# A change to a kernel

A Trainium2 kernel in raw Bass. Each change is traced through the code before it is run; then its result is given, and at the end why.

## The inputs

From the reference program:

~~~python
kernel_name = 'mk_conv_attn_hybrid_d2_conv_nchw128_r2_a4537f'
~~~

The reference program's inputs, by name, type and shape:

~~~text
x: float32 [4, 64, 32, 32]
L0_conv_ln1_w: float32 [64]
L0_conv_ln1_b: float32 [64]
L0_conv_qkv_w: float32 [192, 64]
L0_conv_proj_w: float32 [64, 64]
L0_conv_proj_b: float32 [64]
L0_conv_ln2_w: float32 [64]
L0_conv_ln2_b: float32 [64]
L0_conv_fc1_w: float32 [128, 64]
L0_conv_fc1_b: float32 [128]
L0_conv_fc2_w: float32 [64, 128]
L0_conv_fc2_b: float32 [64]
L1_attn_Wq: float32 [512, 64]
L1_attn_Wk: float32 [512, 64]
L1_attn_Wv: float32 [512, 64]
L1_attn_Wu: float32 [64, 512]
L1_attn_bu: float32 [64]
L1_ffn_W: float32 [64, 64]
L1_ffn_V: float32 [64, 64]
L1_ffn_gamma: float32 [64]
L1_ffn_beta: float32 [64]
~~~

## The kernel

This version passes the check below. Parts that the changes do not touch are left out, as marked.

~~~python
from contextlib import ExitStack
import concourse.bass as bass
from concourse import mybir
F32 = mybir.dt.float32
BF16 = mybir.dt.bfloat16
I32 = mybir.dt.int32
ALU = mybir.AluOpType
ACT = mybir.ActivationFunctionType
AX_X = mybir.AxisListType.X
P = 128
B, C, N = 4, 64, 1024
HALF = N // 2
H0 = 4
HD = C // H0
HP = P // H0
KT = N // P
PARTS = 3
RUNS = (((0, 0), (1, 1)), ((0, 1), (0, 2)), ((1, 0), (2, 0)))
TERMS = sum(len(r) for r in RUNS)
KQ = TERMS * HD
QT = KT // 2
ROWS = H0 * QT
PIECES = ROWS * 2
UNITS = KT * 2
H1 = 8
W = 32
TQ = 4
TG = HALF // TQ
NG = P // (H1 * TQ)
GU = TG // NG
GK = W + TQ
BLOCKS = HALF // W
BK = 2 * W
BQ = H1 * W
PAD = W - 1
XW = HALF + W
WX_PARTS = B + 1
STAGES = 4
TOKS = 2
PAIRS = BLOCKS // 2
PPS = PAIRS // STAGES
PPT = PAIRS // TOKS
UPS = GU // STAGES
UPB = UPS // 2
RC = HALF // STAGES
GSEL = 2
UPG = GU // GSEL
UQ = NG * TQ
M1_ROWS = GSEL * PARTS * UPG
MASKED = -1e30
L = 8
CH = HALF // L
RUNNERS = 2
BR = B // RUNNERS
COLS = BR * CH
PASSES = 2
WARM = 1 + (PASSES - 1) * L
NORM_CUTS = (0, 1, 3, L - 1, L)
ALL_PASSES = 2 * CH
START_TOL = 2.0 ** -18
GRAM_LIMIT = 4.0
VECTORS = ["ln1_w", "ln1_b", "proj_b", "ln2_w", "ln2_b", "fc1_b", "fc2_b", "attn_b", "gamma", "beta"]
FIRST = {"mean_c": P, "center": P, "vectors": len(VECTORS)}
SECOND = {"wq": P, "wk": P, "wv": P}
HEADS = {"wk_heads": P, "wq_heads": P}
REST = {"ident": P, "mean_all": P, "shift_half": P, "den_select": P, "window_mask": UPB * 2 * GK + P,
        "block_ones": C, "unit_tokens": P, "part_scale": 4, "wproj": C, "wproj_c": P, "wfc1": 2 * P, "wfc2": C, "w_in": P, "v_rec": P}
EARLY = {"w1q": H1 * C, "w1k": H1 * C, "w1v": H1 * C, "w1u": H1 * C, "unit_select": UPG * P}
def layernorm_stages(b, which, i=0):
    return [(n, b, which, i) for n in ("ln_mean", "ln_square", "ln_var", "ln_scale")]
def project_stages(b):
    return [*layernorm_stages(b, 1), ("project", b), ("split", b), ("project_v", b)]
def max_stages(b, half, units, done=0):
    pieces = [("max_piece", b, half, i) for i in range(done, PIECES)]
    per = -(-len(pieces) // (units - 1))
    out = [pieces[i * per:(i + 1) * per] for i in range(units - 1)]
    return out + [[("max_neg", b, half), ("max_rows", b, half), ("max_parts", b, half)]]
def mlp_stages(b):
    return [("den", b), ("den_exp", b), ("o_norm", b, 0), ("o_norm", b, 1), ("proj", b), *layernorm_stages(b, 2), ("fc1", b), ("fc2", b)]
def merged(main, other, start=0):
    room = [ROOM.get(name, 1.0) for name, *_ in other]
    cost = [0.0 if i < start else COST.get(name, 1.0) for i, (name, *_) in enumerate(main)]
    out, done, total, through = [], 0, 0.0, 0.0
    for x, c in zip(main, cost):
        out.append(x)
        through += c
        while done < len(other) and total + room[done] <= sum(room) * through / sum(cost) + 1e-6:
            if not through:
                break
            total += room[done]
            out.append(other[done])
            done += 1
    return out + other[done:]
UNIFY_CUT = 3
MAX_UNITS = 7
VALUES_AFTER = 4
MAX_EARLY = 4
FIRST_GAP = 3
COST = {"scores": 1.71, "values": 1.77, "max_piece": 0.62}
def unify_parts(b):
    return 2 if b == B - 1 else 1
def out_stages(b, i):
    return [*layernorm_stages(b, 4, i), ("wx", b, i)]
def window_stages(b):
    out = [("keys", b), ("round", b)]
    for h in range(H1):
        out.append(("queries", b, h))
        if h:
            out.append(("round_query", b, h - 1))
    out += [("tokens", b, 0), ("round_query", b, H1 - 1)] + [("tokens", b, r) for r in range(1, TOKS)]
    for r in range(STAGES):
        out += [("windows", b, r), ("win_max", b, r)]
    out += [("win_rows", b), ("win_parts", b), ("blk_scores", b, 0)]
    for r in range(STAGES):
        if r + 1 < STAGES:
            out.append(("blk_scores", b, r + 1))
        out += [("blk_den", b, r), ("blk_pv", b, r), ("blk_out", b, r)]
    unify = [[("unify", b, h, i) for h in range(0, H1, 2)] for i in range(unify_parts(b))]
    if len(unify) > 1:
        at = out.index(("blk_out", b, UNIFY_CUT)) + 1
        first = unify[0] + out_stages(b, 0)
        out[at:] = merged(out[at:], first)
    return out + unify[-1]
def rest_stages(b):
    return [*mlp_stages(b), *layernorm_stages(b, 3), *window_stages(b), *out_stages(b, 0)]
def attend_stages(b):
    out = []
    for half in range(2):
        if half == 0:
            ahead = max_stages(b, 1, MAX_UNITS, 0 if b else MAX_EARLY)
        else:
            ahead = max_stages(b + 1, 0, MAX_UNITS) if b + 1 < B else []
        ahead += [[]] * (KT - len(ahead))
        for j in range(KT):
            u = half * KT + j
            pieces = ahead[j]
            for h in range(H0):
                out += [("scores", b, u, h), *pieces[len(pieces) * h // H0:len(pieces) * (h + 1) // H0]]
                if u and h + 1 == VALUES_AFTER:
                    out.append(("values", b, u - 1))
    return out + [("values", b, UNITS - 1)]
ROOM = {"ln_mean": 4.11, "ln_square": 1.1, "ln_var": 2.94, "ln_scale": 1.52, "den": 1.74, "den_exp": 0.55,
        "o_norm": 5.57, "proj": 2.66, "fc1": 4.2, "fc2": 3.08, "keys": 0.9, "round": 1.3, "round_query": 0.64,
        "queries": 1.0, "tokens": 0.22, "windows": 2.36, "win_max": 0.74, "win_rows": 0.69, "win_parts": 3.81,
        "blk_scores": 1.51, "blk_den": 1.0, "blk_pv": 2.57, "blk_out": 1.5, "unify": 0.49, "wx": 1.38}
LAST_CUT = 1
PRODUCTS_AT = 16
def order_of_stages():
    norm, (project, split, project_v) = project_stages(0)[:4], project_stages(0)[4:]
    pieces = [("max_piece", 0, 0, i) for i in range(PIECES)]
    out = [*norm, ("direct", 0), project, *pieces[:H0], split, project_v]
    for i in range(H0, PIECES, H0):
        out += pieces[i:i + H0]
        if i >= PRODUCTS_AT:
            out += [("products", k) for k in range((i - PRODUCTS_AT) // H0 * 2, (i - PRODUCTS_AT) // H0 * 2 + 2)]
    out += [*max_stages(0, 0, 2)[-1], *(("max_piece", 0, 1, i) for i in range(MAX_EARLY))]
    for b in range(B):
        main = attend_stages(b)
        first = project_stages(b + 1) if b < B - 1 else []
        other = rest_stages(b - 1) if b else []
        start = FIRST_GAP * len(first)
        if first:
            main[:start] = [y for i, x in enumerate(main[:start])
                            for y in ([x, first[i // FIRST_GAP]] if i % FIRST_GAP == FIRST_GAP - 1 else [x])]
            start += len(first)
        if b + 1 == B:
            cut = other.index(("blk_scores", b - 1, LAST_CUT))
            end = other.index(("ln_mean", b - 1, 4, 0))
            other, late, norm = other[:cut], other[cut:end], other[end:end + 4]
        out += [*([("masks",)] if b == 1 else []), *merged(main, other, start)]
    early = mlp_stages(B - 1)
    out += merged(late, early)
    for x, y in zip(norm, layernorm_stages(B - 1, 3)):
        out += [x, y]
    return out + [("wx", B - 2, 0), *window_stages(B - 1), *out_stages(B - 1, 1)]
def build(nc, a, out):
    with ExitStack() as ctx:
        def sb(name, shape, dt=F32):
            return ctx.enter_context(nc.sbuf_tensor(name, shape, dt))
        def sem(name):
            return ctx.enter_context(nc.semaphore(name))
        pack = {n: sb("s_" + n, [P, sum(cols.values())]) for n, cols in (("first", FIRST), ("second", SECOND), ("rest", REST))}
        zs = sb("zs", [P, TG * H1 * TQ])
        pack["early"] = zs[:, 0:sum(EARLY.values())]
        x3 = sb("x3", [P, B, HALF])
        pack["heads"] = x3[:, 0, 0:sum(HEADS.values())]
        t = {}
        for which, cols in (("first", FIRST), ("second", SECOND), ("heads", HEADS), ("rest", REST), ("early", EARLY)):
            at = 0
            for n, width in cols.items():
                t[n] = pack[which][:, at:at + width]
                at += width
        v = {n: t["vectors"][:, i:i + 1] for i, n in enumerate(VECTORS)}
        for n in ("w1q", "w1k", "w1v", "w1u"):
            t[n] = t[n].rearrange("p (h m) -> p h m", h=H1)
        t["wfc1"] = t["wfc1"].rearrange("p (a m) -> p a m", a=2)
        t["unit_select"] = t["unit_select"][0:M1_ROWS + UQ, :].rearrange("p (u m) -> p u m", u=UPG)
        v_cross = t["unit_tokens"]
        eps = sb("eps", [P, 1])
        unit_sel = sb("unit_sel", [M1_ROWS + UQ, UPG, P], BF16)
        win_mask = sb("win_mask", [P, UPB * 2 * GK + P], BF16)
        abd = sb("abd", [P, H1, P])
        gbd = sb("gbd", [P, H1, P])
        zeros16 = abd[:, :, :].rearrange("p h m -> p (h m)").bitcast(BF16)
        ones16 = unit_sel[:, :, :].rearrange("p u m -> p (u m)")
        X = sb("X", [P, B, HALF])
        ln_q = sb("ln_q", [P, HALF])
        ln_l = sb("ln_l", [P, HALF])
        ln_r = sb("ln_r", [P, HALF])
        x_ln = sb("x_ln", [P, HALF])
        qk_bias = sb("qk_bias", [P, 2, 2])
        v_bias = sb("v_bias", [P, 1])
        fc1_bias = sb("fc1_bias", [P, 1])
        proj_bias = sb("proj_bias", [P, 1])
        qk_part = sb("qk_part", [P, 2, PARTS, HALF], BF16)
        hi_rows, mid_rows, lo_rows = (qk_part[:, :, r, :] for r in range(PARTS))
        qk_rest = sb("qk_rest", [P, 2, HALF])
        QX_all = [sb(f"QX{i}", [P, 2, H0, HALF], BF16) for i in range(2)]
        KX_all = [sb(f"KX{i}", [P, 2, H0, HALF], BF16) for i in range(2)]
        QX = [x[0:KQ + PARTS, :, :, :] for x in QX_all]
        KX = [x[0:KQ + PARTS, :, :, :] for x in KX_all]
        VT = [sb(f"VT{i}", [P, KT, H0, HP]) for i in range(2)]
# ... lines 223 to 266 left out
        T = ctx.enter_context(nc.psum_tensor("T", [P, 3, 512], F32))
        O = ctx.enter_context(nc.psum_tensor("O", [P, 512], F32))
        R = ctx.enter_context(nc.psum_tensor("R", [P, 4, 512], F32))
        scratch = nc.dram_tensor("qk_scratch", [B, 2, 2, PARTS, HD, H0, HALF], BF16, kind="Internal").ap()
        names = """x0_in first_in second_in heads_in x_in rest_in early_in fills pool_fills unit_sel_done abd_mm gbd_mm abd_done
            ln_ctr ln_sq ln_var ln_log ln_rstd ln_norm
            bias_mm bias_done direct_mm k_direct q_direct fold_mm fold_done qk_mm v_mm qk_hi qk_rst qk_mid qk_lo qk_dram qk_in v_copied
            max_mm max_red negmax negmax_t mx_h mx_r mx_m mx_done shift_in
            st_mm exp_done pv_mm o_copied den_in den_mm den_log rden_done den_prod rden_new o_normed proj_mm x1_done
# ... lines 276 to 283 left out
        def half_rows(h):
            return slice(h * C, (h + 1) * C)
        def block_of(pair, odd):
            return pair // 2 * 4 + pair % 2 + 2 * odd
        def qk_rows(q, half):
            return half_rows(q ^ half)
        def bias_bank(half):
            return (R[:, 3, :], O[:, :])[half]
        timeline = order_of_stages()
        lns = [a for name, *a in timeline if name == "ln_mean"]
        def ln_no(b, which, i=0):
            return lns.index([b, which, i])
        def ln_cols(b, which, i):
            r0, r1 = unify_rounds(b, i) if which == 4 else (0, STAGES)
            return slice(r0 * RC, r1 * RC)
        def ln_in(b, which, i):
            return {1: X[:, b, :], 2: x1[:, :], 3: x2s[b % 2][:, :], 4: x3[:, b, :]}[which][:, ln_cols(b, which, i)]
        def apart(b, which=2):
            return b == B - 1 and which in (2, 3)
        def ln_bufs(b, which, i=0):
            return {n: x[:, ln_cols(b, which, i)] for n, x in (last_ln if apart(b, which) else own_ln).items()}
        def ln_bank(b, which, i, k):
            if apart(b, which):
                bank = T[:, k, :]
            elif which == 4 and i + 1 < unify_parts(b):
                bank = R[:, 3 - k, :]
            elif which == 4 and b == B - 1:
                bank = T[:, k, :]
            else:
                bank = R[:, k, :]
            return bank[:, ln_cols(b, which, i)]
        def chunks(b, i):
            c = ln_cols(b, 4, i)
            return slice(c.start // L, c.stop // L)
        def wx_bank(b, i):
            return R[:, 2 if i + 1 < unify_parts(b) else 1, :][:, ln_cols(b, 4, i)]
        def ln_dst(b, which, i=0):
            if which < 3:
                return x_ln[:, :]
            if which == 3:
                return xn
            return ln_bufs(b, which, i)["ln_d"] if (b, which) == (B - 2, 4) else xh[:, ln_cols(b, which, i)]
        def pair(b):
            return T[:, 0:2, :] if apart(b) else R[:, 0:2, :]
        def single(b):
            return T[:, 2, :] if apart(b) else R[:, 0, :]
        QK_READS = sum(len(r) // len({term[q] for term in r}) for r in RUNS for q in range(2))
        def head_rows(h):
            return slice(h * HP, h * HP + HD)
        def direct_bank(q, half):
            return T[:, 1, :] if q == 0 else (T[:, 0, :], O[:, :])[half]
        def max_place(b, half, i):
            if (b, half) == (0, 0):
                rest, h = divmod(i, H0)
                nt, kh = divmod(rest, 2)
            else:
                h, rest = divmod(i, QT * 2)
                nt, kh = divmod(rest, 2)
            return h, nt, kh
        def v_bank(b):
            return R[:, 2 if b < 2 else 0, :]
        def recip_bufs(b):
            return (last_rlog, last_rden, last_rstep) if apart(b) else (rlog[:, :, :], rden[:, :, :], rstep[:, :, :])
        def dens(b):
            return pair(b) if apart(b) else den_sb[:, :, :]
        def unify_rounds(b, i):
            return (0, STAGES) if unify_parts(b) == 1 else ((0, UNIFY_CUT), (UNIFY_CUT, STAGES))[i]
        def ring_count(name, b, *rest):
            if name == "scores":
                return "exp_done", (b * UNITS + rest[0]) * H0 + rest[1] + 1
            if name == "max_piece":
                return "max_red", (2 * b + rest[0]) * PIECES + rest[1] + 1
            return "mx_r", 2 * b + rest[0] + 1
        banks = [T[:, 0, :], T[:, 1, :], T[:, 2, :], R[:, 3, :], R[:, 0, :], R[:, 1, :], R[:, 2, :]]
        OWN, LENT = (0, 1, 2), (3, 6)
        ring, ring_free, lent_free, norm_free = {}, {}, {}, []
        def plan_ring():
            shared, owner, turn = (*OWN, 3), {}, {}
            for at, (name, b, *rest) in enumerate((*a, None)[:max(2, len(a))] for a in timeline):
# ... lines 363 to 367 left out
                elif item == ("ln_mean", 2, 1, 0):
                    shared = (*OWN, *LENT)
                    norm_free.extend((owner[4], owner[5]))
                elif name == "blk_scores" and rest == [0]:
                    shared, lent_free[b] = OWN, [owner[i] for i in LENT]
                elif name == "blk_den" and rest == [STAGES - 1]:
                    shared = (*OWN, *LENT)
                    for i in LENT:
# ... lines 376 to 381 left out
        def unify_bank(b, i, odd):
            return R[:, (2 if i + 1 < unify_parts(b) else 0) + odd, :]
        def s1_bank(b, r):
            return T[:, 0:2, :] if b == B - 1 and r % 2 else R[:, 2:4, :]
        def den1_bank(b, r):
            return R[:, 0:2, :]
        def pv1_bank(b, r):
            return [T[:, 2, :], O[:, :]] if b == B - 1 else [R[:, 0, :], R[:, 1, :]]
        def win_bank(b, r):
            return R[:, 2:4, :] if b == B - 1 and r % 2 == 0 else R[:, 0:2, :]
        def z_banks(b):
            return 4 if b == B - 1 else 2
        def z_cast_of(h):
            return (z16[:, :, h, :].rearrange("p (i t) q -> p i t q", i=BLOCKS),
                    z[:, :, h, :].rearrange("p i (t q) -> p i t q", q=TQ))
        def z_copies(b, h):
            bank = R[:, h % z_banks(b), :].rearrange("p (i q) -> p i q", q=W)
            if h % 2 == 0:
                return [(z[:, :, h, :], bank)]
            return [(z[half_rows(half), :, h, :], bank[half_rows(1 - half), :, :]) for half in range(2)]
        def rden1(b, r):
            return last_rden if b == B - 1 and r % 2 else rden[:, :, :]
        def rnn_bank(step, i):
            bank = (T[:, 0, :], T[:, 1, :], T[:, 2, :], R[:, 3, :])[2 * i + step % 2]
            return bank[:, 0:COLS].rearrange("p (b c) -> p b c", b=BR)
        own_ln = {"ln_d": den_sb[:, 0, :], "ln_q": ln_q[:, :], "ln_l": ln_l[:, :], "ln_r": ln_r[:, :]}
        def run(stages):
            for name, *args in timeline:
                if name in stages:
                    stages[name](*args)
        block = ctx.enter_context(nc.Block())
        @block.sync
        def _(sp):
            def load_x(b0, b1, signal):
                for half in range(2):
                    sp.dma_start(X[half_rows(half), b0:b1, :],
                                 a["x"][b0:b1, :, half * HALF:(half + 1) * HALF].rearrange("b c n -> c b n")).then_inc(g[signal], 16)
# ... lines 419 to 424 left out
            def relayout(b):
# ... lines 426 to 434 left out
                for run_ in RUNS:
                    for q, dst in enumerate((QX[b % 2], KX[b % 2])):
                        parts = sorted({term[q] for term in run_})
                        p0, n = parts[0], len(parts)
                        for again in range(len(run_) // n):
                            at = row + again * HD
                            sp.dma_start(dst[at:at + n * HD, :, :, :].rearrange("p a h n -> p a (h n)"),
                                         scratch[b, :, q, p0:p0 + n].rearrange("a r d h n -> (r d) a (h n)")
                                         ).then_inc(g["qk_in"], 16)
                    row += len(run_) * HD
            def shift_rows(b, half):
                sp.wait_ge(g["mx_done"], 2 * b + half + 1)
                sp.dma_start(QX[b % 2][KQ:KQ + PARTS, half, :, :].rearrange("p h (t n) -> p (h t) n", n=P),
                             mx_part[:, :]).then_inc(g["shift_in"], 16)
            def spread_den(b, u):
                half, j = divmod(u, KT)
                if j < KT - 1 or apart(b):
                    return
                sp.wait_ge(g["o_copied"], 2 * b + half + 1)
                for h in range(H0):
                    sp.dma_start(den_sb[h * HP:h * HP + HD, half, :], o_sb[h * HP + HD:(h + 1) * HP, half, :]).then_inc(g["den_in"], 16)
            run({"split": relayout, "max_parts": shift_rows, "values": spread_den})
            def store():
                for half in range(2):
                    sp.dma_start(out[:, :, half * HALF:(half + 1) * HALF].rearrange("b c n -> c b n"),
                                 res[half_rows(half), :, :]).then_inc(g["out_done"], 16)
# ... lines 461 to 470 left out
        def _(pool):
# ... lines 472 to 480 left out
            pool.wait_ge(g["pool_fills"], 6)
            def round_query(b, h):
                n = b * H1 + h
                if b == B - 1:
                    if h % 2:
                        return
                    n = b * H1 + h // 2
                pool.wait_ge(g["z_copied"], b * H1 + h + 1)
                if n:
                    pool.wait_ge(g["z_cast"], n)
                if b and h == 0:
                    pool.wait_ge(g["fin_mm"], b)
                nc.gpsimd.tensor_copy(*z_cast_of(h)).then_inc(g["z_cast"], 1)
            def split(b):
                for half in range(2):
                    pool.wait_ge(g["qk_rst"], 2 * b + half + 1)
                    nc.gpsimd.tensor_copy(mid_rows[:, half, :], qk_rest[:, half, :]).then_inc(g["qk_mid"], 1)
                for half in range(2):
                    pool.wait_ge(g["qk_mid"], 2 * b + half + 1)
                    last = nc.gpsimd.tensor_tensor(lo_rows[:, half, :], qk_rest[:, half, :], mid_rows[:, half, :], ALU.subtract)
                last.then_inc(g["qk_lo"], 1)
            run({"round_query": round_query, "split": split})
            pool.wait_ge(g["unit_sel_done"], 1)
            nc.gpsimd.memset(v_cross, 0.0).then_inc(g["cross_zero"], 1)
            pool.wait_ge(g["cross_zero"], 1)
            nc.gpsimd.tensor_copy(v_cross[half_rows(0), half_rows(1)], t["v_rec"][half_rows(0), half_rows(0)]).then_inc(g["cross_done"], 1)
        @block.tensor
        def _(pe):
            mm = nc.tensor.matmul
            def keep_clock(n, src=zeros16, bank=T[:, 2, :]):
                for _ in range(n):
                    mm(bank, src[:, 0:P], src[:, 0:512], start=True, stop=True)
            def in_columns(bank, left, right):
                for j in range(0, P, 32):
                    last = mm(bank[j:j + 32, :], left[:, j:j + 32], right, start=True, stop=True)
                return last
            def ln_mean(b, which, i):
                if which == 1 and b >= 3:
                    pe.wait_ge(g["wx_copied"], b - 2)
                elif which == 1 and b:
                    pe.wait_ge(g["qk_rst"], 2 * b)
                    pe.wait_ge(g["x_in"], 32)
                    if b == 1:
                        pe.wait_ge(g["fold_done"], 3)
                    elif b == 2:
                        for free in norm_free:
                            pe.wait_ge(g[free[0]], free[1])
                elif which == 2:
                    pe.wait_ge(g["x1_done"], b + 1)
                elif which == 3:
                    pe.wait_ge(g["x2_done"], b + 1)
                elif which == 4:
                    pe.wait_ge(g["x3_done"], b + 1 + i)
                in_columns(ln_bank(b, which, i, 0), t["center"], ln_in(b, which, i)).then_inc(g["ln_ctr"], 1)
            def ln_var(b, which, i):
                if which == 1 and b < 1:
                    keep_clock(2)
                pe.wait_ge(g["ln_sq"], ln_no(b, which, i) + 1)
                in_columns(ln_bank(b, which, i, 1), t["mean_c"], ln_bufs(b, which, i)["ln_q"]).then_inc(g["ln_var"], 1)
            def direct(b):
                keep_clock(4)
                pe.wait_ge(g["heads_in"], 16)
                pe.wait_ge(g["second_in"], 16)
                for half in range(2):
                    for q, w in enumerate(("wq", "wk")):
                        mm(bias_bank(half)[qk_rows(q, half), 0:1], t[w][half_rows(half), half_rows(half)], v["ln1_b"][half_rows(half), :],
                           start=True, stop=True)
                for q, w in enumerate(("wq_heads", "wk_heads")):
                    last = mm(bias_bank(q)[:, 1:2], t[w][half_rows(0), :], v["ln1_b"][half_rows(0), :], start=True, stop=True)
                last.then_inc(g["bias_mm"], 1)
                keep_clock(4)
                pe.wait_ge(g["ln_norm"], ln_no(b, 1) + 1)
                for q, half in ((1, 0), (0, 0), (1, 1)):
                    if half:
                        pe.wait_ge(g["bias_done"], 2)
                    mm(direct_bank(q, half), t[("wq_heads", "wk_heads")[q]][half_rows(half), :], x_ln[half_rows(half), :],
                       start=True, stop=True).then_inc(g["direct_mm"], 1)
            def project(b):
                pe.wait_ge(g["ln_norm"], ln_no(b, 1) + 1)
                for half in range(2):
                    for q, w in enumerate(("wq", "wk")):
                        last = mm(R[qk_rows(q, half), half, :], t[w][half_rows(half), half_rows(half)], x_ln[half_rows(half), :],
                                  start=True, stop=True)
                    last.then_inc(g["qk_mm"], 1)
            def project_v(b):
                if b == 1:
                    pe.wait_ge(g["abd_done"], 4)
                elif b >= 2:
                    pe.wait_ge(g["qk_rst"], 2 * b + 1)
                for j in range(QT):
                    last = mm(v_bank(b)[:, j * P:(j + 1) * P], x_ln[:, j * P:(j + 1) * P], t["wv"], start=True, stop=True)
                last.then_inc(g["v_mm"], 1)
            def max_piece(b, half, i):
                h, nt, kh = max_place(b, half, i)
                if (b, half) == (0, 0):
                    if i == 0:
                        pe.wait_ge(g["k_direct"], 1)
                        pe.wait_ge(g["q_direct"], 1)
                    elif i == H0:
                        pe.wait_ge(g["k_direct"], 2)
                elif i == 0:
                    pe.wait_ge(g["qk_in"], 16 * QK_READS * (b + 1))
                free = ring_free["max_piece", b, half, i]
                if free:
                    pe.wait_ge(g[free[0]], free[1])
                tokens_, keys_ = slice(nt * P, (nt + 1) * P), slice(kh * HALF, (kh + 1) * HALF)
                if (b, half) == (0, 0):
                    sides = q_heads[head_rows(h), tokens_], k_heads[head_rows(h), keys_]
                else:
                    sides = QX[b % 2][0:KQ, half, h, tokens_], KX[b % 2][0:KQ, kh, h, :]
                in_columns(ring["max_piece", b, half, i], *sides).then_inc(g["max_mm"], 1)
            def max_rows(b, half):
                pe.wait_ge(g["negmax"], 2 * b + half + 1)
                free = ring_free["max_rows", b, half]
                if free:
                    pe.wait_ge(g[free[0]], free[1])
                mm(ring["max_rows", b, half][0:PARTS * ROWS, 0:P], neg_max[:], t["ident"],
                   start=True, stop=True).then_inc(g["negmax_t"], 1)
            def scores(b, u, h):
                half, j = divmod(u, KT)
                if j == 0 and h == 0:
                    pe.wait_ge(g["shift_in"], 16 * (2 * b + half + 1))
                free = ring_free["scores", b, u, h]
                if free:
                    pe.wait_ge(g[free[0]], free[1])
                in_columns(ring["scores", b, u, h], KX[b % 2][:, j // QT, h, j % QT * P:(j % QT + 1) * P], QX[b % 2][:, half, h, :]).then_inc(g["st_mm"], 1)
            def values(b, u):
                half, j = divmod(u, KT)
                n = b * UNITS + u
                if u == 0:
                    pe.wait_ge(g["v_copied"], b + 1)
                if n == 0:
                    pe.wait_ge(g["abd_done"], 4)
                elif j == 0:
                    pe.wait_ge(g["o_copied"], 2 * b + half)
                pe.wait_ge(g["exp_done"], H0 * (n + 1))
                for h in range(H0):
                    last = mm(O[h * HP:(h + 1) * HP, :], VT[b % 2][:, j, h, :], probs[:, u % 2, h, :],
                              start=(j == 0), stop=(j == KT - 1))
                last.then_inc(g["pv_mm"], 1)
            def den(b):
                if not apart(b):
                    return
                pe.wait_ge(g["o_copied"], 2 * (b + 1))
                for half in range(2):
                    last = mm(pair(b)[:, half, :], t["den_select"], o_sb[:, half, :], start=True, stop=True)
                last.then_inc(g["den_mm"], 1)
            def proj(b):
                if b + 2 < B:
                    pe.wait_ge(g["qk_rst"], 2 * (b + 3))
                    pe.wait_ge(g["v_copied"], b + 3)
                elif not apart(b):
                    pe.wait_ge(g["wx_copied"], b)
                for half in range(2):
                    pe.wait_ge(g["o_normed"], 2 * b + half + 1)
                    last = mm(single(b)[half_rows(half), :], t["wproj"], o_norm[:, half, :], start=True, stop=True)
                last.then_inc(g["proj_mm"], 1)
            def fc1(b):
                pe.wait_ge(g["ln_norm"], ln_no(b, 2) + 1)
                for half in range(2):
                    last = mm(pair(b)[:, half, :], t["wfc1"][half_rows(half), half, :], x_ln[half_rows(half), :], start=True, stop=True)
                last.then_inc(g["fc1_mm"], 1)
            def fc2(b):
                pe.wait_ge(g["gelu_done"], b + 1)
                for half in range(2):
                    last = mm(single(b)[half_rows(half), :], t["wfc2"], hid[:, half, :], start=True, stop=True)
                last.then_inc(g["fc2_mm"], 1)
            def keys(b):
                if b == B - 1:
                    keep_clock(3, ones16)
            def queries(b, h):
                if h == 0:
                    pe.wait_ge(g["ln_norm"], ln_no(b, 3) + 1)
                    if b == B - 1:
                        pe.wait_ge(g["wx_copied"], b)
                if h % 2:
                    return
                if h >= z_banks(b):
                    pe.wait_ge(g["z_copied"], b * H1 + h - z_banks(b) + 2)
                    if b == B - 1:
                        pe.wait_ge(g["z_moved"], (h - z_banks(b)) // 2 + 1)
                for odd in range(2):
                    for half in range(2):
                        last = mm(R[half_rows(half ^ odd), (h + odd) % z_banks(b), :], abd[half_rows(half), h + odd, half_rows(half)],
                                  xn[half_rows(half), :], start=True, stop=True)
                    last.then_inc(g["z_mm"], 1)
            def tokens(b, r):
                pe.wait_ge(g["z_copied"], b * H1 + H1 - z_banks(b) + 1 + r)
                if b == B - 1:
                    pe.wait_ge(g["z_moved"], 2 + r)
                if r == 0:
                    pe.wait_ge(g["xp_pad"], b + 1)
                for k in range(PPT):
                    first = block_of(r * PPT + k, 0) * W
                    last = nc.tensor.transpose(R[:, r, k * P:(k + 1) * P], xp[:, first:first + P], t["ident"])
                last.then_inc(g["tok_mm"], 1)
            def windows(b, r):
                if r == 0:
                    pe.wait_ge(g["xbd_cast"], b + 1)
                    pe.wait_ge(g["z_cast"], H1 * (b + 1) - (H1 // 2 if b == B - 1 else 0))
                    if b == B - 1:
                        pe.wait_ge(g["z_cast_odd"], H1 // 2)
                if b < B - 1:
                    pe.wait_ge(*((g["sw_max"], b * STAGES + r) if r else (g["tok_copied"], (b + 1) * TOKS)))
                elif r == 1:
                    pe.wait_ge(g["tok_copied"], (b + 1) * TOKS)
                elif r:
                    pe.wait_ge(g["sw_max"], b * STAGES + r - 1)
                for k in range(2):
                    bank = win_bank(b, r)[:, k, :]
                    for gi in range(NG):
                        rows = slice(gi * 32, (gi + 1) * 32)
                        mm(bank[rows, 0:UPB * 2 * GK], win_mask[:, UPB * 2 * GK:][:, rows], win_mask[:, 0:UPB * 2 * GK], start=True, stop=False)
                    for i in range(UPB):
                        for gi in range(NG):
                            tg = ((r * 2 + k) * UPB + i) * NG + gi
                            last = mm(bank[gi * 32:(gi + 1) * 32, i * 2 * GK:(i + 1) * 2 * GK], z16[:, tg, :, :],
                                      xbd16[:, :, tg * TQ:tg * TQ + GK], start=False, stop=(i == UPB - 1))
                last.then_inc(g["sw_mm"], 1)
            def win_rows(b):
                if b == B - 1:
                    keep_clock(3, ones16)
                pe.wait_ge(g["m1_rep"], b + 1)
                by_head = t["ident"].rearrange("p (g h q) -> p h g q", g=NG, h=H1)
                for gs in range(GSEL):
                    last = mm(R[0:M1_ROWS, 0, gs * P:(gs + 1) * P], neg_m1[:, gs, :, :], by_head, start=True, stop=True)
                last.then_inc(g["m1_t"], 1)
            def blk_scores(b, r):
                n = b * STAGES + r
                if r == 0:
                    if b == B - 1:
                        keep_clock(7, ones16)
                    pe.wait_ge(g["m1_done"], b + 1)
                    for free in lent_free[b]:
                        pe.wait_ge(g[free[0]], free[1])
                elif b + 1 < B:
                    pe.wait_ge(g["p1_exp"], n)
                elif r >= 2:
                    pe.wait_ge(g["p1_exp"], n - 1)
                s1 = s1_bank(b, r)
                for half in range(2):
                    for k in range(PPS):
                        i = r * PPS + k
                        by_head = s1[:, half, k * BQ:(k + 1) * BQ].rearrange("p (h q) -> p h q", h=H1)
                        for uu in range(2):
                            mm(by_head[:, :, uu * UQ:(uu + 1) * UQ], unit_sel[:, (i % 4) * 4 + uu * 2 + half, :], m1_part[:, i // 4, :],
                               start=(k == 0 and uu == 0), stop=False)
                for k in range(PPS):
                    for odd in range(2):
# ... lines 730 to 734 left out
            def blk_den(b, r):
                n = b * STAGES + r
                pe.wait_ge(g["p1_exp"], n + 1)
                if b == B - 1 and r:
                    pe.wait_ge(g["den1_log"], n)
                elif r:
                    pe.wait_ge(g["y1_done"], n)
                for half in range(2):
                    for odd in range(2):
                        last = mm(den1_bank(b, r)[half_rows(half), odd, :], t["block_ones"][half_rows(odd), :], p1[half_rows(odd), r % 2, half, :],
                                  start=True, stop=True)
                last.then_inc(g["den1_mm"], 1)
# ... lines 747 to 759 left out
            def unify(b, h0, i):
                r0, r1 = unify_rounds(b, i)
                if h0 == 0:
                    pe.wait_ge(g["y1_done"], b * STAGES + r1)
                for odd in range(2):
                    for half in range(2):
                        last = mm(unify_bank(b, i, odd)[half_rows(odd ^ half), r0 * RC:r1 * RC], gbd[half_rows(half), h0 + odd, half_rows(half)],
                                  y1[half_rows(half), h0 + odd, r0 * RC:r1 * RC], start=(h0 == 0), stop=(h0 + 2 == H1))
                if h0 + 2 == H1:
                    last.then_inc(g["fin_mm"], 1)
            def wx_(b, i):
                if i == 1:
                    keep_clock(3, ones16)
                pe.wait_ge(g["ln_norm"], ln_no(b, 4, i) + 1)
                mm(wx_bank(b, i), t["w_in"], ln_dst(b, 4, i), start=True, stop=True).then_inc(g["wx_mm"], 1)
# ... lines 775 to 809 left out
            def rnn_step(step, i, done, n):
                bank = rnn_bank(step, i)
                prev = ys[:, step - 1] if step else y0
                mm(bank, t["ident"], wx[:, step, i * BR:(i + 1) * BR, :], start=True, stop=False)
                if n is not None:
                    pe.wait_ge(done, n)
                return mm(bank, t["v_rec"], prev[:, i * BR:(i + 1) * BR, :], start=False, stop=True)
            def rnn_start(i, n):
                bank, ends = rnn_bank(0, i), ys[:, L - 1, i * BR:(i + 1) * BR, :]
                pe.wait_ge(g["y_done"], n)
                mm(bank[:, :, 1:CH], t["v_rec"], ends[:, :, 0:CH - 1], start=True, stop=False)
                mm(bank[:, :, 0], v_cross, ends[:, :, CH - 1], start=False, stop=False)
                return mm(bank, t["ident"], wx[:, 0, i * BR:(i + 1) * BR, :], start=False, stop=True)
            pe.wait_ge(g["cross_done"], 1)
            for ps in range(PASSES):
                for step in range(L):
                    if ps == 0 and step in NORM_CUTS:
                        pe.wait_ge(g["bn_done"], NORM_CUTS.index(step) + 1)
                    for i in range(RUNNERS):
                        n = (ps * L + step) * RUNNERS + i + 1
                        last = rnn_step(step, i, g["y_done"], n) if step else rnn_start(i, n)
                        last.then_inc(g["pre_mm"], 1)
                    if ps and step == 0:
                        mm(R[:, 0, 0:B], t["shift_half"], ys[:, L - 1, :, CH - 1], start=True, stop=True).then_inc(g["ends_mm"], 1)
            pe.wait_ge(g["y_done"], (1 + PASSES * L) * RUNNERS)
# ... lines 835 to 850 left out
        def _(act):
            A = nc.scalar.activation
            def direct(b):
                act.wait_ge(g["bias_done"], 2)
                for half in range(2):
                    act.wait_ge(g["direct_mm"], 1 + 2 * half)
                    A(k_heads[:, half * HALF:(half + 1) * HALF], direct_bank(1, half), ACT.Identity, bias=qk_bias[:, 1, 1:2]).then_inc(g["k_direct"], 1)
            def ln_square(b, which, i):
                act.wait_ge(g["ln_ctr"], ln_no(b, which, i) + 1)
                A(ln_bufs(b, which, i)["ln_q"], ln_bank(b, which, i, 0), ACT.Square).then_inc(g["ln_sq"], 1)
            def ln_var(b, which, i):
                buf = ln_bufs(b, which, i)
                act.wait_ge(g["ln_var"], ln_no(b, which, i) + 1)
                A(buf["ln_l"], ln_bank(b, which, i, 1), ACT.Ln, bias=eps[:, 0:1]).then_inc(g["ln_log"], 1)
                act.wait_ge(g["ln_log"], ln_no(b, which, i) + 1)
                A(buf["ln_r"], buf["ln_l"], ACT.Exp, scale=-0.5).then_inc(g["ln_rstd"], 1)
            def project(b):
                if b:
                    act.wait_ge(g["qk_dram"], 64 * b)
                for half in range(2):
                    act.wait_ge(g["qk_mm"], 2 * b + half + 1)
                    A(hi_rows[:, half, :], R[:, half, :], ACT.Identity, bias=qk_bias[:, half, 0:1]).then_inc(g["qk_hi"], 1)
            def project_v(b):
                act.wait_ge(g["v_mm"], b + 1)
                if b == 0:
                    act.wait_ge(g["pool_fills"], 3)
                if b >= 2:
                    act.wait_ge(g["pv_mm"], UNITS * (b - 1))
                for half in range(2):
                    last = A(VT[b % 2][:, half * QT:(half + 1) * QT, :, 0:HD],
                             v_bank(b).rearrange("p (j a h d) -> p a j h d", j=QT, a=2, h=H0)[:, half], ACT.Copy)
                last.then_inc(g["v_copied"], 1)
            def scores(b, u, h):
                n = b * UNITS + u
                if n >= 2 and h == 0:
                    act.wait_ge(g["pv_mm"], n - 1)
                act.wait_ge(g["st_mm"], H0 * n + h + 1)
                A(probs[:, u % 2, h, :], ring["scores", b, u, h], ACT.Exp, scale=HD ** -0.5).then_inc(g["exp_done"], 1)
            def den(b):
                if apart(b):
                    act.wait_ge(g["den_mm"], 1)
                else:
                    act.wait_ge(g["den_in"], 16 * 2 * H0 * (b + 1))
                A(recip_bufs(b)[0], dens(b), ACT.Ln).then_inc(g["den_log"], 1)
            def den_exp(b):
                act.wait_ge(g["den_log"], b + 1)
                if b and not apart(b):
                    act.wait_ge(g["y1_done"], STAGES * b)
                A(recip_bufs(b)[1], recip_bufs(b)[0], ACT.Exp, scale=-1.0).then_inc(g["rden_done"], 1)
            def fc1(b):
                act.wait_ge(g["fc1_mm"], b + 1)
                A(hid[:, :, :], pair(b), ACT.Gelu, bias=fc1_bias[:, 0:1]).then_inc(g["gelu_done"], 1)
                nc.scalar.preload_act_table_set("natural_log_exp_and_others")
            def queries(b, h):
                act.wait_ge(g["z_mm"], b * H1 + h + 1)
                for dst, ps in z_copies(b, h)[:1 if b == B - 1 else 2]:
                    last = A(dst, ps, ACT.Copy)
                last.then_inc(g["z_copied"], 1)
            def blk_scores(b, r):
                n = b * STAGES + r
                act.wait_ge(g["s1_mm"], n + 1)
                if n >= 2:
                    act.wait_ge(g["pv1_mm"], n - 1)
                A(p1[:, r % 2, :, :], s1_bank(b, r), ACT.Exp).then_inc(g["p1_exp"], 1)
            def blk_den(b, r):
                n = b * STAGES + r
                act.wait_ge(g["den1_mm"], n + 1)
                if r and b == B - 1:
                    act.wait_ge(g["rden1_done"], n)
                A(rlog[:, :, :], den1_bank(b, r), ACT.Ln).then_inc(g["den1_log"], 1)
                act.wait_ge(g["den1_log"], n + 1)
                if r >= 2 or (r and b + 1 < B):
                    act.wait_ge(g["y1_done"], n - (b == B - 1))
                A(rden1(b, r), rlog[:, :, :], ACT.Exp, scale=-1.0).then_inc(g["rden1_done"], 1)
            def wx_(b, i):
                act.wait_ge(g["wx_mm"], b + 1 + i)
                A(wx[:, :, b, chunks(b, i)], wx_bank(b, i).rearrange("p (c s) -> p s c", s=L), ACT.Copy).then_inc(g["wx_copied"], 1)
# ... lines 928 to 955 left out
            def states(step, i):
                return A(ys[:, step, i * BR:(i + 1) * BR, :], rnn_bank(step, i), ACT.Sigmoid)
# ... lines 958 to 961 left out
            for ps in range(PASSES):
                for step in range(L):
                    if ps and step == L - 1:
                        act.wait_ge(g["y0_done"], 1)
                    for i in range(RUNNERS):
# ... lines 967 to 977 left out
        def _(dve):
            TT, TS, STT = nc.vector.tensor_tensor, nc.vector.tensor_scalar, nc.vector.scalar_tensor_tensor
            def masks():
                dve.wait_ge(g["early_in"], 16)
                dve.wait_ge(g["rest_in"], 16)
                nc.vector.tensor_copy(win_mask[:], t["window_mask"])
                for gs in range(GSEL):
                    nc.vector.tensor_copy(m1_part[M1_ROWS:M1_ROWS + UQ, gs, :], t["unit_tokens"][M1_ROWS:M1_ROWS + UQ, :])
                nc.vector.tensor_copy(unit_sel[:], t["unit_select"]).then_inc(g["unit_sel_done"], 1)
            def ln_scale(b, which, i):
                buf = ln_bufs(b, which, i)
                dve.wait_ge(g["ln_rstd"], ln_no(b, which, i) + 1)
                if which == 3 and b:
                    dve.wait_ge(g["s1_mm"], STAGES * b)
                dst, centered = ln_dst(b, which, i), ln_bank(b, which, i, 0)
                if which < 3:
                    last = STT(dst, centered, v[f"ln{which}_w"], buf["ln_r"], ALU.mult, ALU.mult)
                else:
                    last = TT(dst, centered, buf["ln_r"], ALU.mult)
                last.then_inc(g["ln_norm"], 1)
            def direct(b):
                dve.wait_ge(g["bias_mm"], 1)
                for half in range(2):
                    nc.vector.tensor_copy(qk_bias[:, half, :], bias_bank(half)[:, 0:2]).then_inc(g["bias_done"], 1)
                dve.wait_ge(g["bias_done"], 2)
                dve.wait_ge(g["direct_mm"], 2)
                TS(q_heads[:], direct_bank(0, 0), qk_bias[:, 0, 1:2], None, ALU.add).then_inc(g["q_direct"], 1)
            def project(b):
                if b:
                    dve.wait_ge(g["qk_lo"], b)
                    rest_of_parts(b)
            def split(b):
                if b == 0:
                    rest_of_parts(b)
            def rest_of_parts(b):
                for half in range(2):
                    dve.wait_ge(g["qk_hi"], 2 * b + half + 1)
                    STT(qk_rest[:, half, :], R[:, half, :], qk_bias[:, half, 0:1], hi_rows[:, half, :], ALU.add, ALU.subtract).then_inc(g["qk_rst"], 1)
            def max_piece(b, half, i):
                h, nt, kh = max_place(b, half, i)
                row, n = h * QT + nt, (2 * b + half) * PIECES + i
                dve.wait_ge(g["max_mm"], n + 1)
                nc.vector.tensor_reduce(part_max[:, row, kh:kh + 1], ring["max_piece", b, half, i], AX_X, ALU.max).then_inc(g["max_red"], 1)
            def max_neg(b, half):
                dve.wait_ge(g["max_red"], (2 * b + half + 1) * PIECES)
                for p in range(PARTS):
                    last = nc.vector.tensor_reduce(neg_max[:, p, :], part_max[:, :, :], AX_X, ALU.max, negate=True)
                last.then_inc(g["negmax"], 1)
            def max_rows(b, half):
                hn = 2 * b + half
                dve.wait_ge(g["negmax_t"], hn + 1)
                rows = ring["max_rows", b, half][0:PARTS * ROWS, 0:P]
                nc.vector.tensor_copy(mx_hi[:], rows).then_inc(g["mx_h"], 1)
                dve.wait_ge(g["mx_h"], hn + 1)
                STT(mx_rest[:], mx_hi[:], t["part_scale"][0:PARTS * ROWS, 2:3], rows, ALU.mult, ALU.add).then_inc(g["mx_r"], 1)
            def max_parts(b, half):
                hn = 2 * b + half
                dve.wait_ge(g["mx_r"], hn + 1)
                nc.vector.tensor_copy(mx_mid[:], mx_rest[:]).then_inc(g["mx_m"], 1)
                dve.wait_ge(g["mx_m"], hn + 1)
                if hn:
                    dve.wait_ge(g["shift_in"], 16 * hn)
                STT(mx_part[:], mx_mid[:], t["part_scale"][0:PARTS * ROWS, 3:4], mx_rest[:], ALU.mult, ALU.add).then_inc(g["mx_done"], 1)
            def values(b, u):
                half, j = divmod(u, KT)
                if j < KT - 1:
                    return
                dve.wait_ge(g["pv_mm"], b * UNITS + u + 1)
                if b:
                    dve.wait_ge(g["o_normed"], 2 * b)
                nc.vector.tensor_copy(o_sb[:, half, :], O[:]).then_inc(g["o_copied"], 1)
            def o_norm_(b, half):
                if half == 0:
                    dve.wait_ge(g["rden_done"], b + 1)
                n = 2 * b + half + 1
                _, first, step = (x[:, half, :] for x in recip_bufs(b))
                TT(step, dens(b)[:, half, :], first, ALU.mult).then_inc(g["den_prod"], 1)
                dve.wait_ge(g["den_prod"], n)
                STT(step, step, 2.0, first, ALU.subtract, ALU.mult, reverse0=True).then_inc(g["rden_new"], 1)
                dve.wait_ge(g["rden_new"], n)
                TT(o_norm[:, half, :], o_sb[:, half, :], step, ALU.mult).then_inc(g["o_normed"], 1)
            def proj(b):
                dve.wait_ge(g["proj_mm"], b + 1)
                if b == 0:
                    dve.wait_ge(g["fold_done"], 3)
                STT(x1[:], single(b), proj_bias[:], X[:, b, :], ALU.add, ALU.add).then_inc(g["x1_done"], 1)
            def fc2(b):
                dve.wait_ge(g["fc2_mm"], b + 1)
                STT(x2s[b % 2][:], single(b), v["fc2_b"], x1[:], ALU.add, ALU.add).then_inc(g["x2_done"], 1)
            def keys(b):
                dve.wait_ge(g["ln_norm"], ln_no(b, 3) + 1)
                nc.vector.tensor_copy(xp[C:P, 0:PAD], xp[0:C, HALF:HALF + PAD]).then_inc(g["xp_pad"], 1)
            def round_keys(b):
                dve.wait_ge(g["xp_pad"], b + 1)
                for half in range(2):
                    last = nc.vector.tensor_copy(xbd16[half_rows(half), half, :], xp[half_rows(half), :])
                last.then_inc(g["xbd_cast"], 1)
            def round_query(b, h):
                if b < B - 1 or h % 2 == 0:
                    return
                dve.wait_ge(g["z_copied"], b * H1 + h + 1)
                dve.wait_ge(g["z_moved"], h // 2 + 1)
                if h == 1:
                    dve.wait_ge(g["fin_mm"], b)
                nc.vector.tensor_copy(*z_cast_of(h)).then_inc(g["z_cast_odd"], 1)
            def queries(b, h):
                if b == B - 1 and h % 2:
                    dve.wait_ge(g["z_mm"], b * H1 + h + 1)
                    nc.vector.tensor_copy(*z_copies(b, h)[1]).then_inc(g["z_moved"], 1)
            def tokens(b, r):
                dve.wait_ge(g["tok_mm"], b * TOKS + r + 1)
                nc.vector.tensor_copy(x_tok[:, r * PPT:(r + 1) * PPT, :],
                                      R[:, r, :].rearrange("p (k m) -> p k m", m=P)).then_inc(g["tok_copied"], 1)
            def win_max(b, r):
                dve.wait_ge(g["sw_mm"], b * STAGES + r + 1)
                slots = neg_m1[:, r * GSEL // STAGES, 0, :].rearrange("p (r k s) -> p r k s", k=2, s=2 * UPB)[:, r % (STAGES // GSEL)]
                nc.vector.tensor_reduce(slots, win_bank(b, r)[:, :, 0:UPB * 2 * GK].rearrange("p k (s n) -> p k s n", n=GK), AX_X, ALU.max,
                                        negate=True).then_inc(g["sw_max"], 1)
                if r + 1 < STAGES:
                    return
                dve.wait_ge(g["sw_max"], STAGES * (b + 1))
                nc.vector.tensor_copy(neg_m1[:, :, 1, :], neg_m1[:, :, 0, :])
                nc.vector.tensor_copy(neg_m1[:, :, 2, :], neg_m1[:, :, 0, :]).then_inc(g["m1_rep"], 1)
            rows1 = slice(0, PARTS * 2 * UPG)
            def win_rows(b):
                dve.wait_ge(g["m1_t"], b + 1)
                ps = R[rows1, 0, 0:GSEL * P].rearrange("p (g n) -> p g n", g=GSEL)
                nc.vector.tensor_copy(m1_hi[:], ps).then_inc(g["m1_h"], 1)
                dve.wait_ge(g["m1_h"], b + 1)
                STT(m1_rest[:], m1_hi[:], t["part_scale"][rows1, 0:1], ps, ALU.mult, ALU.add).then_inc(g["m1_r"], 1)
            def win_parts(b):
                dve.wait_ge(g["m1_r"], b + 1)
                nc.vector.tensor_copy(m1_mid[:], m1_rest[:]).then_inc(g["m1_m"], 1)
                dve.wait_ge(g["m1_m"], b + 1)
                STT(m1_part[rows1, :, :], m1_mid[:], t["part_scale"][rows1, 1:2], m1_rest[:], ALU.mult, ALU.add).then_inc(g["m1_done"], 1)
            def blk_out(b, r):
                n = b * STAGES + r
                dve.wait_ge(g["rden1_done"], n + 1)
                dve.wait_ge(g["pv1_mm"], n + 1)
                for odd in range(2):
                    cols = y1[:, :, r * RC:(r + 1) * RC].rearrange("p h (a k q) -> p k a h q", k=PPS, a=2)[:, :, odd]
                    last = TT(cols, pv1_bank(b, r)[odd].rearrange("p (k h q) -> p k h q", k=PPS, h=H1),
                              rden1(b, r)[:, odd, :].rearrange("p (k h q) -> p k h q", k=PPS, h=H1), ALU.mult)
                last.then_inc(g["y1_done"], 1)
            def wx_part(b, i):
                dve.wait_ge(g["wx_copied"], b + 1 + i)
                nc.vector.bn_stats(bn_parts[:, b + i, :], wx[:, :, b, chunks(b, i)]).then_inc(g["bn_part"], 1)
            def unify(b, h0, i):
                if h0 + 2 < H1:
                    return
                r0, r1 = unify_rounds(b, i)
                dve.wait_ge(g["fin_mm"], b + 1 + i)
                cols = slice(r0 * RC, r1 * RC)
                STT(x3[:, b, cols], unify_bank(b, i, 0)[:, cols], v["attn_b"], x2s[b % 2][:, cols], ALU.add, ALU.add).then_inc(g["x3_even"], 1)
                dve.wait_ge(g["x3_even"], b + i + 1)
                for half in range(2):
                    rows = half_rows(half)
                    last = TT(x3[rows, b, cols], x3[rows, b, cols], unify_bank(b, i, 1)[half_rows(1 - half), cols], ALU.add)
                last.then_inc(g["x3_done"], 1)
# ... lines 1137 to 1164 left out
            def result(step):
                return TT(res[:].rearrange("p b (c s) -> p b c s", s=L)[:, :, :, step], ys[:, step],
                          x3[:].rearrange("p b (c s) -> p b c s", s=L)[:, :, :, step], ALU.add)
            def new_starts(dst, last_sem):
                nc.vector.tensor_copy(dst[:, :, 1:CH], ys[:, L - 1, :, 0:CH - 1])
                nc.vector.tensor_copy(dst[:, :, 0], R[:, 0, 0:B]).then_inc(last_sem, 1)
# ... lines 1171 to 1204 left out
def kernel(**inputs):
# ... lines 1206 to 1210 left out
    def both(m):
        o = np.zeros((2 * m.shape[0], 2 * m.shape[1]), m.dtype)
        o[:m.shape[0], :m.shape[1]] = m
        o[m.shape[0]:, m.shape[1]:] = m
        return o
    def twice(x):
        return np.concatenate([x, x])
# ... lines 1218 to 1226 left out
    for q in range(TQ):
        arr["window_mask"][q, :UPB * 2 * GK] = np.tile(np.where((k >= q) & (k - q < W), 0.0, MASKED), UPB * 2)
# ... lines 1229 to 1247 left out
    for n, i in (("wq_heads", 0), ("wk_heads", 1)):
        heads = np.zeros((C, H0, HP), f)
        heads[:, :, :HD] = wqkv[i * C:(i + 1) * C].T.reshape(C, H0, HD)
        arr[n] = np.tile(heads.reshape(C, P), (2, 1))
# ... lines 1252 to 1261 left out
    def padded(m):
        return np.concatenate([m, np.zeros_like(m)])
# ... lines 1264 to 1280 left out
    for n in arrays:
        aps[n] = nc.dram_tensor(n, arrays[n].shape, mybir.dt.from_np(arrays[n].dtype), kind="ExternalInput").ap()
    out = nc.dram_tensor("result", (B, C, N), F32, kind="ExternalOutput").ap()
# ... lines 1284 to 1287 left out
~~~

## The check

Each version is built for the chip and then run in the instruction-level simulator with its race detector on. The run must end, and the outputs must be finite and agree with the reference within bounds. A version can fail by a data race, a semaphore race, a deadlock, NaN or inf, wrong values, a read of memory that it has not written, or a refusal by the build. The simulator fills memory that was never written with NaN and refuses most reads of bytes that still belong to an earlier tile.

## Change 1, to the kernel above

~~~diff
--- before.py
+++ after.py
@@ -94,7 +94,7 @@
 UNIFY_CUT = 3
 MAX_UNITS = 7
 VALUES_AFTER = 4
-MAX_EARLY = 4
+MAX_EARLY = 0
 FIRST_GAP = 3
 COST = {"scores": 1.71, "values": 1.77, "max_piece": 0.62}
 def unify_parts(b):
~~~

### Trace

1. The diff has one hunk: `MAX_EARLY = 4` becomes 0. It has two uses. `order_of_stages` emits `("max_piece", 0, 1, i) for i in range(MAX_EARLY)` after `max_stages(0, 0, 2)[-1]`, and `attend_stages(0)` calls `max_stages(b, 1, MAX_UNITS, 0 if b else MAX_EARLY)`. The order of stages on PE, DVE and the ring of banks for b = 0 changes. No shape, buffer or semaphore is renamed.

2. Piece counts. `ROWS` = 4·4 = 16 and `PIECES` = 32. Before: done = 4, 28 pieces, per = ceil(28/6) = 5, giving lists 5,5,5,5,5,3 and the max_neg group. After: 32 pieces, per = 6, giving 6,6,6,6,6,2 and the group at j = 6. Each piece 0..31 of (0,1) is still emitted once, in order. `max_red` values, `(2*b+half)*PIECES+i`, still run 32..63 on DVE, so `max_neg` waiting for 64 is met. The counts agree.

3. Order at the join. Before, after `max_parts(0,0)` came max_piece (0,1,0..3), then scores(0,0,0). After, scores(0,0,0) comes directly. In `attend_stages`, `out += [("scores", b, u, h), *pieces[...]]` puts the scores first; with 6 pieces and h = 0, the slice is 0:1, so max_piece(0,1,0) follows scores(0,0,0). The `first` stages of batch 1 go in only after every third item, so none comes earlier.

4. Which waits moved with the removed pieces? `max_piece` has `elif i == 0: pe.wait_ge(g["qk_in"], 16 * QK_READS * (b + 1))`. The (0,0) branch does not take it: it waits on `k_direct` and `q_direct` and reads `q_heads`, `k_heads`. So in the printed PE code, the first wait on `qk_in` is at (0,1,0). That was before every scores call; it is now after scores(0,0,0).

5. What does `qk_in` guard? `relayout(0)`, run at `split`, issues DMAs `sp.dma_start(dst[at:at + n * HD, ...` into QX[0] and KX[0]. `QK_READS`: run 0 gives 1+1, run 1 gives 2+1, run 2 gives 1+2, so 8 DMAs and a full count of 128. They fill rows 0..95 (`KQ` = 6·16).

6. What does scores(0,0,0) read and wait for? It reads `KX[b % 2][:, j // QT, h, ...]` and `QX[b % 2][:, half, h, :]`, all 128 partitions, rows 0..95 included. Its waits are `shift_in` ≥ 16 and a possible `ring_free` wait, which names `exp_done`, `max_red` or `mx_r`. No `qk_in` among them.

7. Question: does `shift_in` ≥ 16 imply the relayout has landed? `shift_rows(0,0)` waits only on `mx_done` ≥ 1 and writes rows 96..98 of QX[0]. The chain behind `mx_done` is mx_m, mx_r, mx_h, negmax_t, negmax, max_red, max_mm, k_direct and q_direct, all from `direct`; the DRAM round trip is not in it. On the SP queue the shift is issued after the eight reads, but the Trainium skill's DMA page says completion is not FIFO per issuing engine. The shift covers other rows and counts on another semaphore. It closes nothing.

8. Could another PE wait stand in? `project_v(0)` has no b = 0 wait but x_ln data; `project(0)` waits `ln_norm`. The `products` stage and part of `relayout` are left out; the printed lines of neither `shift_rows` nor scores depend on them for `qk_in`. `max_red` from (0,0) pieces descends from the direct path. Thus scores(0,0,0) reads QX[0] and KX[0] with eight DMA writes not ordered before it.

9. Later reads: from max_piece(0,1,0) onward PE has waited for 128, so scores(0,0,1) is covered. For b ≥ 1, `max_piece(b,0,0)` sits in half 1 of batch b-1, before scores(b,...). Only scores(0,0,0) is exposed.

10. Remaining places. The ring is computed from the timeline, so `ring_free` follows the new order; part of `plan_ring` is left out. `max_parts(0,1)` lands at j = 6 of half 0, ahead of scores(0,8,0) waiting `shift_in` 32, so no cycle appears there. VALUES_AFTER placement is the same.

11. Weighing. The unordered pair exists on every schedule. Thirty-two score maxima precede it, so the DMAs would probably have landed by then, with right values and no NaN; the race detector is what should report it. A read of unwritten bytes is possible only if the DMAs are late. Forecast: a data race between the relayout DMAs into QX[0]/KX[0] and scores(0,0,0).

Verdict before the run: it fails with a data race (chance of passing: 5 in 100).

### Result

The version failed with a data race.

~~~text
RaceCondition: Single-core race (core 0)
READ(QX0) without proper synchronization with prior op WRITE(QX0) that updates qk_in to 16, but this READ only waited on qk_in >= 0. The prior op is SDMA packets on HWDGE queue of SP (qSPDynamicHW) engines 0,1,2,3,4,5,6,7,8,9,10,11,12,13,14,15 (#12 on engine 0).
Prior Instruction I-66 :  SP DMACopy wait:S[qk_dram]>=64 out=[dt.bfloat16@QX0_set:[[4096, 32], [2048, 2], [1, 2048]]] in=[dt.bfloat16@qk_scratch_set:[[2048, 32], [196608, 2], [1, 2048]]] queue=qSPDynamicHW mode=Copy oob_is_err=True cce_op=AluOpType.bypass single_packet=False ant_dge_precooked=True  update:S[qk_in]+=16
Current Instruction I-572 :  PE Matmult wait:S[max_red]>=30 out=[dt.float32@T_set+512:[[1536, 32], [1, 512]]] in=[dt.bfloat16@QX0_set:[[4096, 99], [1, 512]], dt.bfloat16@KX0_set:[[4096, 99], [1, 32]]] start_tensor_calc=True stop_tensor_calc=True tile_size=(128, 32) tile_position=(0, 0) 
~~~

## Trying a fix

Steps 4 to 8 already found this fault. I-66 is one of the eight `qk_in` reads, one that goes into `QX0`; I-572 is the matmul of scores(0,0,0), reading 99 rows with `qk_in` waited only to 0. That first reader needs the full count of 128, which `shift_in` does not supply.

~~~diff
--- before.py
+++ after.py
@@ -600,4 +600,6 @@
                 half, j = divmod(u, KT)
                 if j == 0 and h == 0:
+                    if half == 0:
+                        pe.wait_ge(g["qk_in"], 16 * QK_READS * (b + 1))
                     pe.wait_ge(g["shift_in"], 16 * (2 * b + half + 1))
                 free = ring_free["scores", b, u, h]
~~~

The wait for 128 now stands before the first read of `QX0` and `KX0`, and later PE reads follow it. For b ≥ 1 it repeats a count that max_piece(b,0,0) has already awaited. Relayout b + 1 follows project(b + 1), which PE issues after this wait, so its increments should not race. The relayout needs nothing from scores, so no cycle appears. The main risk is a second fault in the new bank order, where lines of `plan_ring` are left out. Chance of passing: 90 in 100.

The patched version passed the check.

The run confirms that the wait closes the race and that no second fault appears in the new bank order under this check; the patched version was not run on a chip. It cures the fault and keeps `MAX_EARLY = 0`. The try's sentence that the relayout needs nothing from scores rests partly on lines of `relayout` that are left out. It is plain only for a relayout and the scores of its own batch, since a later relayout writes `QX[b % 2]` again, which the scores of batch b - 2 read. The run ended, so the new wait closed no cycle.

## Why change 1 failed

The deciding rule, from the Trainium skill's DMA page, is that completion is not FIFO per issuing engine. Before the change, the wait in piece (0, 1, 0) came first in PE's order and so also protected the scores read behind it.

A chip could be harmed too. `shift_rows` writes three partitions from 48 rows, so by the page's rule for the engine count it likely uses three engines, and its semaphore says nothing about the other thirteen that the relayout DMA uses. The preceding maxima may hide it in time.

The trace in hindsight. The forecast was right, for the true cause. Steps 4, 6 and 7 decided it, in their account of the waits.

Step 2 is false in calling 32..63 the `max_red` values: `(2*b+half)*PIECES+i` is the piece's index `n`, and these pieces take the semaphore to 33..64, which is why `max_neg` waiting for 64 is met. Step 6 is false in "all 128 partitions": `KX[b % 2]` and `QX[b % 2]` are slices `[0:KQ + PARTS]`, 96 + 3 = 99 rows. Step 8 is false in "no b = 0 wait but x_ln data": `project_v` has no wait of its own at b = 0.

Recounted and correct: pieces 6,6,6,6,6,2, eight DMAs, 128, and `shift_in` 32. Step 7 did not count the shift's engines, though its conclusion stands.

Steps 8 and 10 touched left-out lines (`products`, `plan_ring`). The message shows that the ring's wait gave no cover, and the patched version passed with that ring order unchanged.

To carry over. When a reordering moves an instruction that carries the only wait for a DMA, look for another reader of the same buffer that now comes first. A later DMA's semaphore on the same HWDGE queue does not stand in for the missing wait unless it covers every engine the earlier one used for the bytes being read.
